# A change to a kernel

A Trainium2 kernel in raw Bass. Each change is traced through the code before it is run; then its result is given, and at the end why.

## The inputs

From the reference program:

~~~python
kernel_name = 'mk_decoder_postln_d1_seqx_r8_e1b203'
~~~

The reference program's inputs, by name, type and shape:

~~~text
x: float32 [1, 1024, 128]
ctx_1024: float32 [1, 6404, 128]
mask_SxS2_ik0: int32 [1024, 6404]
L0_attn_Wq: float32 [128, 128]
L0_attn_bq: float32 [128]
L0_attn_Wk: float32 [128, 8]
L0_attn_bk: float32 [8]
L0_attn_Wv: float32 [128, 8]
L0_attn_bv: float32 [8]
L0_attn_Wo: float32 [128, 128]
L0_attn_bo: float32 [128]
L0_xattn_Wq: float32 [128, 128]
L0_xattn_bq: float32 [128]
L0_xattn_Wk: float32 [128, 128]
L0_xattn_bk: float32 [128]
L0_xattn_Wv: float32 [128, 128]
L0_xattn_bv: float32 [128]
L0_xattn_Wo: float32 [128, 128]
L0_xattn_bo: float32 [128]
L0_ffn_router_w: float32 [8, 128]
L0_ffn_router_b: float32 [8]
L0_ffn_expert_w: float32 [8, 128, 128]
L0_ffn_expert_b: float32 [8, 128]
~~~

## The kernel

This version passes the check below. Parts that the changes do not touch are left out, as marked.

~~~python
from contextlib import ExitStack
from functools import partial
import concourse.bass as bass
from concourse import mybir
F32 = mybir.dt.float32
BF16 = mybir.dt.bfloat16
I32 = mybir.dt.int32
U8 = mybir.dt.uint8
ALU = mybir.AluOpType
ACT = mybir.ActivationFunctionType
AX = mybir.AxisListType
ds = bass.ds
P = 128
D = 128
Q = 1024
QT = Q // P
HEADS = 16
DH = D // HEADS
GH = 2
NG = HEADS // GH
KEYS = 6404
PAIR = 256
NP = -(-KEYS // PAIR)
KPAD = NP * PAIR
FRONT = KPAD - KEYS
NB = KPAD // P
SELF_PAIRS = Q // PAIR
MIN_PAIRS = 3
SPLIT = 3
SROWS = SPLIT * SPLIT * DH
PEN = SROWS
MAXROW = SROWS + 1
KR = MAXROW + SPLIT
CH = GH * PAIR // P
NBANK = GH * QT * PAIR // 512
E = 8
EPS = 1e-5
SCALE = float(DH) ** -0.5
PENALTY = -(2.0 ** 100)
VW = DH + 1
def decoder_layer(nc, t, out):
    ctx = ExitStack()
    with ctx:
        def sb(name, shape, dt=F32):
            return ctx.enter_context(nc.sbuf_tensor(name, shape, dt))
        def ps(name, shape):
            return ctx.enter_context(nc.psum_tensor(name, shape, F32))
        def sem(name):
            return ctx.enter_context(nc.semaphore(name))
        def dram(name, shape, dt):
            return nc.dram_tensor(name, shape, dt, kind="Internal").ap()
# ... lines 52 to 67 left out
        Kx = sb("Kx", [P, 3, GH, KPAD], BF16)
        prob = sb("prob", [P, CH, Q])
        Vs = sb("Vs", [P, Q // P, VW])
        Vx = sb("Vx", [P, NB, HEADS, VW])
        vst = sb("vst", [P, 2, GH, VW])
        real = sb("real", [P, NB])
        ctxs = sb("ctxs", [P, PAIR])
# ... lines 75 to 85 left out
        mxp = sb("mxp", [GH * QT, SPLIT, P], BF16)
        osb = sb("osb", [P, 512])
        rden = sb("rden", [P, 4, 2 * GH])
        attn = sb("attn", [P, QT, D])
# ... lines 90 to 105 left out
        coefT = sb("coefT", [E, P])
        qf, qr = prob[:, 0, :], prob[:, 1, :]
        qp = prob[:, 2:4, :].bitcast(BF16)[:, :, :].rearrange("p a q -> p (a q)")[:, 0:SPLIT * Q] \
            .rearrange("p (a q) -> p a q", a=SPLIT)
        aT = prob[:, 0, :]
        kp8 = [m_[0:DH, h * 4:h * 4 + 4, :].rearrange("p a b -> p (a b)") for m_, h in ((grow, 0), (grow, 1), (gcol, 0))]
        kf8 = gint[0:DH, 0:4, :].rearrange("p a b -> p (a b)").bitcast(F32)
# ... lines 113 to 123 left out
        ST = [ps(f"ST{n}", [P, Q]) for n in range(2)]
        SR = [ps(f"SR{n}", [P, 512]) for n in range(2)]
        O = ps("O", [P, 512])
        M = ps("M", [P, 512])
# ... lines 128 to 139 left out
        def S(name):
            return sems[name]
        block = ctx.enter_context(nc.Block())
        def kstack(a, g, rows, hh, start, size):
            if a == "s":
                return Kself[0:rows, ds(start, size)]
            return Kx[0:rows, g % 3, hh, ds(start, size)]
        def loop(eng, start, end):
            if isinstance(end, int):
                yield from range(start, end)
            else:
                with eng.Fori(start, end) as i:
                    yield i
        def at(eng, value):
            return value if isinstance(value, int) else eng.snap(value)
        def wait_count(eng, semaphore, value):
            eng.wait_ge(semaphore, value)
            eng.sem_inc(S("passed"), 1)
        def pe_attention(pe, a, n, n1, general):
            rows_r = SROWS if a == "s" else SROWS + 1
            def row_bank(g, U, i, j):
                pe.wait_ge(S(a + "_row_free"), U * NBANK + (j + 1))
                hh = j // (NBANK // GH)
                for r in range(2):
                    qt = 2 * (j % (NBANK // GH)) + r
                    o = SR[j % 2][:, r * PAIR:(r + 1) * PAIR]
                    mm = nc.tensor.matmul(o, Qs[0:rows_r, GH * g + hh, qt * P:(qt + 1) * P],
                                          kstack(a, g, rows_r, hh, i * PAIR, PAIR),
                                          start=True, stop=not general, skip_group_check=True)
                    if general:
                        mm = nc.tensor.matmul(o, penI[:, :], grow[:, qt, :], start=False, stop=True,
                                              skip_group_check=True)
                mm.then_inc(S(a + "_row_ready"), 1)
            def row_begin(U):
                if general:
                    pe.wait_ge(S("grow_ready"), U + 1)
            def row_end():
                if general:
                    pe.drain().then_inc(S("grow_free"), 1)
            def column(g, T, i, c):
                b, hh = c // GH, c % GH
                pe.wait_ge(S(a + "_exp"), T * CH + (c + 1))
                if general and c == 0:
                    pe.wait_ge(S("gcol_ready"), T + 1)
                for half in range(2):
                    mm = nc.tensor.matmul(ST[c % 2][:, half * 512:(half + 1) * 512],
                                          kstack(a, g, KR, hh, i * PAIR + b * P, P),
                                          Qs[0:KR, GH * g + hh, half * 512:(half + 1) * 512],
                                          start=True, stop=not general, skip_group_check=True)
                    if general:
                        for qt in range(4 * half, 4 * half + 4):
                            mm = nc.tensor.matmul(ST[c % 2][:, qt * P:(qt + 1) * P],
                                                  gcol[:, qt, b * P:(b + 1) * P], penI[:, :],
                                                  start=False, stop=(qt % 4 == 3),
                                                  skip_group_check=True)
                mm.then_inc(S(a + "_col_ready"), 1)
                if general and c == CH - 1:
                    pe.drain().then_inc(S("gcol_free"), 1)
            def values(T, i, b, back=0):
                pe.wait_ge(S(a + "_exp"), T * CH + (GH * b + GH + 2 - CH * back))
                if a == "x":
                    pe.wait_ge(S("v_staged"), T * 2 + (b + 1 - 2 * back))
                for hh in range(GH):
                    for half in range(2):
                        r = 32 * (2 * hh + half)
                        v = Vs[:, 2 * i + b, :] if a == "s" else vst[:, b, hh, :]
                        mm = nc.tensor.matmul(O[r:r + VW, :], v,
                                              prob[:, GH * b + hh, half * 512:(half + 1) * 512],
                                              start=False, stop=False, skip_group_check=True)
                mm.then_inc(S(a + "_pv"), 1)
            def clear_o(g):
                if g:
                    pe.wait_ge(S(a + "_o_copied"), g)
                nc.tensor.matmul(O[:, :], zrow[:, 0:P], zrow[:, :], start=True, stop=False,
                                 skip_group_check=True)
            def max_turn(g):
                pe.wait_ge(S(a + "_mx"), n1 * (g + 1))
                if g >= 2:
                    pe.wait_ge(S(a + "_normed"), g - 1)
                nc.tensor.transpose(M[0:GH * QT, 0:P], mx[:, g % 2, :], ident[:, :]) \
                    .then_inc(S(a + "_mx_turned"), 1)
            def o_turn(g):
                pe.wait_ge(S(a + "_o_copied"), g + 1)
                pe.wait_ge(S(a + "_mx_copied"), min(g + 2, NG))
                for t_ in range(4):
                    mm = nc.tensor.transpose(M[:, t_ * P:(t_ + 1) * P], osb[:, t_ * P:(t_ + 1) * P],
                                             ident[:, :])
                mm.then_inc(S(a + "_o_turned"), 1)
            def loaded(g):
                if a == "x":
                    pe.wait_ge(S(f"kx_in{g % 3}"), n * (4 * 16 * (g // 3 + 1)))
            loaded(0)
            row_begin(0)
            for j in range(NBANK):
                row_bank(0, 0, 0, j)
            row_end()
            for i in loop(pe, 1, n):
                row_begin(i)
                for j in range(NBANK):
                    row_bank(0, i, i, j)
                row_end()
            loaded(1)
            row_begin(n)
            for j in range(NBANK):
                row_bank(1, n, 0, j)
                if j == 1:
                    max_turn(0)
            row_end()
            for g in range(NG):
                rows = g + 1 < NG
                T0 = at(pe, n * g)
                pe.wait_ge(S(f"{a}_max_in{g % 2}"), 16 * SPLIT * (g // 2 + 1))
                U0 = at(pe, T0 + n + 1)
                if rows:
                    row_begin(U0)
                column(g, T0, 0, 0)
                if rows:
                    row_bank(g + 1, U0, 1, 0), row_bank(g + 1, U0, 1, 1)
                column(g, T0, 0, 1)
                if rows:
                    row_bank(g + 1, U0, 1, 2), row_bank(g + 1, U0, 1, 3)
                column(g, T0, 0, 2)
                clear_o(g)
                if rows:
                    row_bank(g + 1, U0, 1, 4), row_bank(g + 1, U0, 1, 5)
                if g:
                    o_turn(g - 1)
                column(g, T0, 0, 3)
                if rows:
                    row_bank(g + 1, U0, 1, 6), row_bank(g + 1, U0, 1, 7)
                    row_end()
                values(T0, 0, 0)
                for i in loop(pe, 1, n1):
                    T = at(pe, T0 + i)
                    U = at(pe, T + n + 1)
                    if rows:
                        row_begin(U)
                    column(g, T, i, 0)
                    if rows:
                        row_bank(g + 1, U, i + 1, 0), row_bank(g + 1, U, i + 1, 1)
                    column(g, T, i, 1)
                    if rows:
                        row_bank(g + 1, U, i + 1, 2), row_bank(g + 1, U, i + 1, 3)
                    values(T, i - 1 if a == "s" else None, 1, back=1)
                    column(g, T, i, 2)
                    if rows:
                        row_bank(g + 1, U, i + 1, 4), row_bank(g + 1, U, i + 1, 5)
                    column(g, T, i, 3)
                    if rows:
                        row_bank(g + 1, U, i + 1, 6), row_bank(g + 1, U, i + 1, 7)
                        row_end()
                    values(T, i, 0)
                more = g + 2 < NG
                T = at(pe, T0 + n1)
                U = at(pe, T + n + 1)
                if more:
                    loaded(g + 2)
                    row_begin(U)
                column(g, T, n1, 0)
                if more:
                    row_bank(g + 2, U, 0, 0), row_bank(g + 2, U, 0, 1)
                column(g, T, n1, 1)
                if rows:
                    max_turn(g + 1)
                values(T, n1 - 1 if a == "s" else None, 1, back=1)
                column(g, T, n1, 2)
                if more:
                    row_bank(g + 2, U, 0, 2), row_bank(g + 2, U, 0, 3)
                column(g, T, n1, 3)
                if more:
                    row_bank(g + 2, U, 0, 4), row_bank(g + 2, U, 0, 5)
                values(T, n1, 0)
                if more:
                    row_bank(g + 2, U, 0, 6), row_bank(g + 2, U, 0, 7)
                    row_end()
                values(T, n1, 1)
            o_turn(NG - 1)
        def act_attention(act, a, n):
            with act.Fori(0, n * NG) as T:
                for c in range(CH):
                    act.wait_ge(S(a + "_col_ready"), T * CH + (c + 1))
                    if c % GH == 0:
                        act.wait_ge(S(a + "_pv"), T * 2 + (c // GH + 1))
                    nc.scalar.activation(prob[:, c, :], ST[c % 2][:, :], ACT.Exp).then_inc(S(a + "_exp"), 1)
        def dve_attention(dve, a, n, n1):
            parts = [0]
            def row_max(g, U, j, first):
                dve.wait_ge(S(a + "_row_ready"), U * NBANK + (j + 1))
                o = mx[:, g % 2, 2 * j:2 * j + 2] if first else mxt[:, 2 * j:2 * j + 2]
                nc.vector.tensor_reduce(o, SR[j % 2][:, :].rearrange("p (r k) -> p r k", r=2), AX.X,
                                        ALU.max).then_inc(S(a + "_row_free"), 1)
            def row_later(g, U, updates):
                for j in range(NBANK):
                    row_max(g, U, j, False)
                dve.wait_ge(S(a + "_row_free"), U * NBANK + (NBANK + 2))
                nc.vector.tensor_tensor(mx[:, g % 2, :], mx[:, g % 2, :], mxt[:, :], ALU.max) \
                    .then_inc(S(a + "_mx"), 1)
                (dve.wait_ge if a == "s" else partial(wait_count, dve))(S(a + "_mx"), updates)
            def split_max(g):
                def chain(ins):
                    parts[0] += 1
                    ins.then_inc(S(a + "_mx_chain"), 1)
                    dve.wait_ge(S(a + "_mx_chain"), parts[0])
                dve.wait_ge(S(a + "_mx_turned"), g + 1)
                if g:
                    dve.wait_ge(S(f"{a}_max_in{(g - 1) % 2}"), 16 * SPLIT * ((g - 1) // 2 + 1))
                nc.vector.tensor_scalar(negm[:, :], M[0:GH * QT, 0:P], -1.0, None, ALU.mult) \
                    .then_inc(S(a + "_mx_copied"), 1)
                dve.wait_ge(S(a + "_mx_copied"), g + 1)
                chain(nc.vector.tensor_copy(mxp[:, 0, :], negm[:, :]))
                chain(nc.vector.tensor_tensor(negr[:, :], negm[:, :], mxp[:, 0, :], ALU.subtract))
                chain(nc.vector.tensor_copy(mxp[:, 1, :], negr[:, :]))
                chain(nc.vector.tensor_tensor(negm[:, :], negr[:, :], mxp[:, 1, :], ALU.subtract))
                nc.vector.tensor_copy(mxp[:, 2, :], negm[:, :]).then_inc(S(a + "_mx_parts"), 1)
                dve.wait_ge(S(a + "_mx_parts"), g + 1)
            def copy_o(g):
                dve.wait_ge(S(a + "_pv"), n * (2 * (g + 1)) + 2)
                nc.vector.tensor_copy(osb[:, :], O[:, :]).then_inc(S(a + "_o_copied"), 1)
            def normalise(g):
                dve.wait_ge(S(a + "_o_turned"), g + 1)
                o = M[:, :].rearrange("p (t h f r) -> p t h f r", t=4, h=GH, f=2)
                nc.vector.reciprocal(rden[:, :, :], M[:, :].rearrange("p (t s r) -> p t s r", t=4, s=4)
                                     [:, :, :, DH]).then_inc(S(a + "_rden"), 1)
                dve.wait_ge(S(a + "_rden"), g + 1)
                rd = rden[:, :, :].rearrange("p t (h f) -> p t h f", h=GH)
                for hh in range(GH):
                    for half in range(2):
                        h0 = (GH * g + hh) * DH
                        ins = nc.vector.tensor_tensor(
                            attn[:, 4 * half:4 * half + 4, h0:h0 + DH], o[:, :, hh, half, 0:DH],
                            rd[:, :, hh, half].unsqueeze(2).to_broadcast([P, 4, DH]), ALU.mult)
                ins.then_inc(S(a + "_normed"), 1)
            dve.sem_inc(S(a + "_row_free"), 2)
            for j in range(NBANK):
                row_max(0, 0, j, True)
            for i in loop(dve, 1, n):
                row_later(0, i, i)
            for j in range(NBANK):
                row_max(1, n, j, True)
                if j == 1:
                    split_max(0)
            for g in range(NG):
                T0 = at(dve, n * g)
                done = at(dve, n1 * (g + 1))
                if g:
                    copy_o(g - 1)
                if g + 1 < NG:
                    row_later(g + 1, at(dve, T0 + n + 1), done + 1)
                if g:
                    normalise(g - 1)
                if g + 1 < NG:
                    for i in loop(dve, 1, n1):
                        row_later(g + 1, at(dve, T0 + n + 1 + i), done + 1 + i)
                    U = at(dve, T0 + n + n)
                    for j in range(NBANK):
                        if g + 2 < NG:
                            row_max(g + 2, U, j, True)
                        if j == 1:
                            split_max(g + 1)
            copy_o(NG - 1)
            normalise(NG - 1)
        def sp_max_rows(sp, a, g):
            sp.wait_ge(S(a + "_mx_parts"), g + 1)
            for k in range(SPLIT):
                sp.dma_start(Qs[MAXROW + k:MAXROW + k + 1, GH * g:GH * (g + 1), :]
                             .rearrange("o h (t f) -> o (h t) f", f=P),
                             mxp[:, k, :]).then_inc(S(f"{a}_max_in{g % 2}"), 16)
        def split3(e, src, rest, parts, chain):
            chain(e.tensor_copy(parts[0], src))
            chain(e.tensor_tensor(rest, src, parts[0], ALU.subtract))
            chain(e.tensor_copy(parts[1], rest))
            chain(e.tensor_tensor(src, rest, parts[1], ALU.subtract))
            chain(e.tensor_copy(parts[2], src))
        def chainer(eng, name):
            n_ = [0]
            def chain(ins):
                n_[0] += 1
                ins.then_inc(S(name), 1)
                eng.wait_ge(S(name), n_[0])
            return chain
        @block.sync
        def _(sp):
            def load(dst, src, name):
                sp.dma_start(dst, src).then_inc(S(name), 16)
# ... lines 424 to 447 left out
            def stack_q(a):
                base = {"s": 0, "x": 1}[a]
                for k in range(SPLIT):
                    sp.wait_ge(S(a + "_q_parts"), 2 * k + 1)
                    load(qd[k], qp[:, k, :], "q_out")
                sp.wait_ge(S("q_out"), 48 * (base + 1))
                for k in range(SPLIT):
                    for b in range(SPLIT):
                        r = (k * SPLIT + b) * DH
                        load(Qs[r:r + DH, :, :], qd[k].rearrange("(h d) q -> d h q", d=DH), a + "_q_in")
# ... lines 458 to 462 left out
            for k in range(SPLIT):
                load(Kself[k * SPLIT * DH:(k + 1) * SPLIT * DH, :], ksd[:, :], "k_in")
            for g in range(NG):
                sp_max_rows(sp, "s", g)
            sp.wait_ge(S("steered"), 1)
# ... lines 468 to 470 left out
            load(tail[0, :].rearrange("(a b) -> a b", a=NB), penr[:, :], "krow")
            with sp.Fori(0, n) as i:
                p = sp.snap(nc.s_assert_within(p0 + i, 0, NP - 1))
                wait_count(sp, S("x_v_ready"), i)
# ... lines 475 to 482 left out
            def load_k(g):
                if g >= 3:
                    wait_count(sp, S("x_pv"), n * (2 * (g - 2)) + 2)
                with sp.Fori(0, n) as i:
                    p = sp.snap(nc.s_assert_within(p0 + i, 0, NP - 1))
                    for k in range(SPLIT):
# ... lines 489 to 496 left out
            for g in range(3):
                load_k(g)
            for g in range(NG):
                sp_max_rows(sp, "x", g)
                if g >= 1 and g + 2 < NG:
                    load_k(g + 2)
            sp.wait_ge(S("x_normed"), NG)
            load(bo[:, :], t["bo_x"].rearrange("(o f) -> o f", o=1).to_broadcast([P, D]), "bo2")
            load(we, t["we"].rearrange("d (e o) -> d e o", e=E), "bo2")
# ... lines 506 to 510 left out
        def _(pool):
# ... lines 512 to 527 left out
            split3(g_, kf8, kr8, [kp8[b] for b in range(SPLIT)], ch)
            half = KPAD // 4
            def load_mask(q):
                if q >= 2:
                    pool.wait_ge(S("mask_used"), 4 * (q - 1))
                pool.dma_start(maskI[q % 2], t["mask"][q * P:(q + 1) * P, :]).then_inc(S(f"mask_in{q % 2}"), 16)
            load_mask(0)
            load_mask(1)
            for q in range(QT):
                pool.wait_ge(S(f"mask_in{q % 2}"), 16 * (q // 2 + 1))
                dst = acc8 if q == 0 else dead8
                for c in range(4):
                    w = slice(c * half, (c + 1) * half)
                    g_.tensor_scalar(dst[:, w], maskI[q % 2][:, w], 0.0, None, ALU.is_equal) \
                        .then_inc(S("mask_used"), 1)
                pool.wait_ge(S("mask_used"), 4 * (q + 1))
# ... lines 544 to 559 left out
                def ch(ins):
                    k[0] += 1
                    ins.then_inc(S("x_k_parts"), 1)
                    wait_count(pool, S("x_k_parts"), c5 + k[0])
                split3(g_, kf[:, :], kr[:, :], [kp[:, b, :] for b in range(SPLIT)], ch)
            def stage_v(g, T, i, b):
                wait_count(pool, S("x_pv"), T * 2 + (b + 1))
                g_.tensor_copy(vst[:, b, :, :], Vx[:, ds(i * 2 + b, 1), GH * g:GH * (g + 1), :]
                               .rearrange("p o h d -> p (o h) d")).then_inc(S("v_staged"), 1)
            def gen_fetch(dst, view, U, i):
                wait_count(pool, S(view + "_free"), U + 1)
                pool.dma_start(gint[:, :, :], t["mask"].rearrange("(t p) k -> p t k", p=P)
                               [:, :, ds(i * PAIR, PAIR)]).then_inc(S(view + "_in"), 16)
                wait_count(pool, S(view + "_in"), U * 16 + 16)
                g_.tensor_scalar(dst[:, :, :], gint[:, :, :], 0.0, None, ALU.is_equal) \
                    .then_inc(S(view + "_ready"), 1)
                wait_count(pool, S(view + "_ready"), U + 1)
            def stream(gen):
                if gen:
# ... lines 579 to 582 left out
                    gen_fetch(grow, "grow", n, 0)
                def step(g, T, i, gr, ir):
                    if gen:
                        gen_fetch(gcol, "gcol", T, i)
                        if gr < NG:
                            gen_fetch(grow, "grow", pool.snap(T + n + 1), ir)
                    stage_v(g, T, i, 0)
                    stage_v(g, T, i, 1)
                for g in range(NG):
                    T0 = at(pool, n * g)
                    with pool.Fori(0, n1) as i:
                        step(g, pool.snap(T0 + i), i, g + 1, i + 1)
                    step(g, pool.snap(T0 + n1), n1, g + 2, 0)
            wait_count(pool, S("vx_made"), n * 4)
            with pool.If(general == 1):
                stream(True)
            with pool.Else():
                stream(False)
        def layer_norm(dve, a, chain):
            for q in range(QT):
                dve.wait_ge(S(a + "_res"), q + 1)
                chain(nc.vector.bn_stats(stat[:, q, :], x[:, q, :]))
                nc.vector.bn_aggr(mv[:, q, :], stat[:, q, :]).then_inc(S(a + "_var"), 1)
            dve.wait_ge(S(a + "_std"), 1)
            chain(nc.vector.reciprocal(rstd[:, :], rstd[:, :]))
        @block.vector
        def _(dve):
            v = nc.vector
            ch = chainer(dve, "dve_chain")
            v.memset(Kself[64:96, :], 1.0).then_inc(S("cst"), 1)
            v.memset(Qs[64:96, :, :], 1.0).then_inc(S("cst"), 1)
            v.memset(Vs[:, :, :], 1.0).then_inc(S("vs_ones"), 1)
            def scaled_q(a, bq):
                dve.wait_ge(S(a + "_q_ready"), 1)
                dve.wait_ge(S("in_x" if a == "s" else "in_w"), 16 * (7 if a == "s" else 14))
                ch(v.tensor_scalar(qf, ST[0][:, :], bq[:, 0:1], SCALE, ALU.add, ALU.mult))
                n_ = [0]
                def c2(ins):
                    n_[0] += 1
                    ins.then_inc(S(a + "_q_parts"), 1)
                    dve.wait_ge(S(a + "_q_parts"), n_[0])
                split3(v, qf, qr, [qp[:, b, :] for b in range(SPLIT)], c2)
            dve.wait_ge(S("s_k_ready"), 1)
            v.tensor_scalar(kf8, ST[1][0:DH, :], bk_s[:, 0:1], None, ALU.add).then_inc(S("s_k_ev"), 1)
            scaled_q("s", bq_s)
            dve.wait_ge(S("s_v_ready"), 1)
            dve.wait_ge(S("vs_ones"), 1)
            v.tensor_tensor(Vs[:, :, 0:DH], M[:, 0:QT * DH].rearrange("p (b d) -> p b d", d=DH),
                            bv_s[:, :].unsqueeze(1).to_broadcast([P, QT, DH]), ALU.add) \
                .then_inc(S("vs_made"), 1)
# ... lines 633 to 650 left out
            ch(v.tensor_copy(cnt[:, :], M[:, 0:NB]))
            ch(v.tensor_scalar(lp[:, 0:NB], cnt[:, :], float(Q), None, ALU.is_lt))
            v.scalar_tensor_tensor(out=lp[:, NB:2 * NB], in0=cnt[:, :], scalar=0.0, in1=lp[:, 0:NB],
                                   op0=ALU.is_gt, op1=ALU.mult).then_inc(S("flags"), 1)
            dve.wait_ge(S("flag_sums"), 1)
            ch(v.tensor_reduce(sm[:, 0, :], M[:, 64:64 + NB].rearrange("p (k b) -> p k b", b=2), AX.X, ALU.max))
            ch(v.tensor_reduce(sc1[:, 1:2], M[:, 64 + NB:64 + 2 * NB], AX.X, ALU.max))
            ch(v.tensor_scalar(sm[:, 0, :], sm[:, 0, :], 0.0, None, ALU.is_gt))
            dve.wait_ge(S("in_w"), 16 * 14)
            ch(v.tensor_tensor(sm[:, 1, :], sm[:, 0, :], down[:, :], ALU.mult))
            ch(v.tensor_reduce(sc1[:, 2:3], sm[:, 1, :], AX.X, ALU.max))
            ch(v.tensor_scalar(sc1[:, 3:4], sc1[:, 2:3], 0.0, None, ALU.is_equal))
            ch(v.tensor_scalar(sc1[:, 4:5], sc1[:, 1:2], 0.0, None, ALU.is_gt))
            ch(v.tensor_tensor(sc1[:, 5:6], sc1[:, 3:4], sc1[:, 4:5], ALU.max))
            ch(v.tensor_scalar(sc1[:, 6:7], sc1[:, 5:6], float(NP), None, ALU.mult))
            ch(v.tensor_tensor(sc1[:, 6:7], sc1[:, 6:7], sc1[:, 2:3], ALU.max))
            ch(v.tensor_scalar(sc1[:, 6:7], sc1[:, 6:7], float(MIN_PAIRS), None, ALU.max))
            ch(v.tensor_scalar(sc1[:, 7:8], sc1[:, 6:7], -1.0, float(NP), ALU.mult, ALU.add))
            ch(v.tensor_copy(steer[0:1, 0:1], sc1[0:1, 7:8]))
            ch(v.tensor_copy(steer[0:1, 1:2], sc1[0:1, 6:7]))
            ch(v.tensor_scalar(steer[0:1, 3:4], sc1[0:1, 6:7], -1.0, None, ALU.add))
            v.tensor_copy(steer[0:1, 2:3], sc1[0:1, 5:6]).then_inc(S("steered"), 1)
            ch(v.tensor_scalar(sc1[:, 0:1], sc1[:, 5:6], -PENALTY, PENALTY, ALU.mult, ALU.add))
# ... lines 674 to 676 left out
            n = dve.snap(dve.value_load(steer[0:1, 1:2], min_val=MIN_PAIRS, max_val=NP))
            n1 = dve.snap(dve.value_load(steer[0:1, 3:4], min_val=MIN_PAIRS - 1, max_val=NP - 1))
            p0 = dve.snap(dve.value_load(steer[0:1, 0:1], min_val=0, max_val=NP - MIN_PAIRS))
            with dve.Fori(0, n) as i:
                dve.wait_ge(S("x_k_ready"), i + 1)
                dve.wait_ge(S("x_k_parts"), i * 5)
                v.tensor_scalar(kf[:, :], ST[0][:, 0:PAIR], bk_x[:, 0:1], None, ALU.add).then_inc(S("x_k_ev"), 1)
                dve.wait_ge(S("x_v_ready"), i + 1)
                for b in range(2):
# ... lines 686 to 690 left out
                    v.tensor_scalar(dst[:, :, 0:DH], vf[:, b, :].rearrange("p (h d) -> p h d", d=DH),
                                    real[:, ds(blk, 1)], None, ALU.mult).then_inc(S("vx_made"), 1)
                    v.tensor_copy(dst[:, :, DH:DH + 1], real[:, ds(blk, 1)].unsqueeze(1)
                                  .to_broadcast([P, HEADS, 1])).then_inc(S("vx_made"), 1)
                dve.wait_ge(S("vx_made"), i * 4 + 4)
            project_out("s")
            scaled_q("x", bq_x)
            dve_attention(dve, "x", n, n1)
            project_out("x")
            dve.wait_ge(S("logits"), 1)
            L = M[:, 0:QT * E].rearrange("p (t e) -> p t e", e=E)
            def bc(a):
                return a.unsqueeze(2).to_broadcast([P, QT, E])
# ... lines 704 to 718 left out
                v.tensor_copy(coefT[:, :], M[0:E, 128:128 + P]).then_inc(S("coefT_copied"), 1)
                dve.wait_ge(S("y_all"), q + 1)
                dve.wait_ge(S("y_bias"), q + 1)
                ch(v.tensor_tensor(x[:, q, :], x[:, q, :], M[:, 256:256 + D], ALU.add))
                for e in range(E):
                    ins = v.scalar_tensor_tensor(out=x[:, q, :], in0=ST[q % 2][:, e * D:(e + 1) * D],
                                                 scalar=lg[:, 5, q, e:e + 1], in1=x[:, q, :],
                                                 op0=ALU.mult, op1=ALU.add)
                    if e + 1 < E:
                        ch(ins)
                ins.then_inc(S("f_res"), 1)
            layer_norm(dve, "f", ch)
            for q in range(QT):
                v.tensor_scalar(attn[:, q, :], x[:, q, :], mv[:, q, 0:1], rstd[:, q:q + 1],
                                ALU.subtract, ALU.mult).then_inc(S("out_done"), 1)
        @block.scalar
        def _(act):
            def std(a):
                act.wait_ge(S(a + "_var"), QT)
                act.wait_ge(S("cst"), 8)
                nc.scalar.activation(rstd[:, :], mv[:, :, 1], ACT.Sqrt, bias=eps[:, 0:1]).then_inc(S(a + "_std"), 1)
            act.sem_inc(S("s_exp"), 2)
            act_attention(act, "s", SELF_PAIRS)
            std("s")
            act.wait_ge(S("steered"), 1)
            n = act.snap(act.value_load(steer[0:1, 1:2], min_val=MIN_PAIRS, max_val=NP))
            act.sem_inc(S("x_exp"), 2)
            act_attention(act, "x", n)
            std("x")
            act.wait_ge(S("shifted"), 1)
            nc.scalar.activation(lg[:, 2], lg[:, 1], ACT.Exp).then_inc(S("router_exp"), 1)
            std("f")
        @block.tensor
        def _(pe):
            mmul = nc.tensor.matmul
            pe.wait_ge(S("in_x"), 16 * 7)
            for h in range(2):
                mm = mmul(ST[1][0:DH, h * 512:(h + 1) * 512], wk_s[:, :], xT[:, h * 512:(h + 1) * 512],
                          start=True, stop=True)
            mm.then_inc(S("s_k_ready"), 1)
            def project_q(a, w):
                for h in range(2):
                    mm = mmul(ST[0][:, h * 512:(h + 1) * 512], w[:, :], xT[:, h * 512:(h + 1) * 512],
                              start=True, stop=True)
                mm.then_inc(S(a + "_q_ready"), 1)
            project_q("s", wq_s)
            for b in range(Q // P):
                mm = mmul(M[:, b * DH:(b + 1) * DH], xT[:, b * P:(b + 1) * P], wv_s[:, :], start=True, stop=True)
            mm.then_inc(S("s_v_ready"), 1)
            pe.wait_ge(S("cst"), 8)
            pe.wait_ge(S("in_w"), 16 * 14)
# ... lines 770 to 775 left out
            pe.sem_inc(S("s_pv"), 2)
            pe_attention(pe, "s", SELF_PAIRS, SELF_PAIRS - 1, False)
            pe.wait_ge(S("s_normed"), NG)
            pe.wait_ge(S("mask_counts"), 1)
            for j in range(NB):
                mm = mmul(M[:, j:j + 1], acc[:, j * P:(j + 1) * P], ones[:, 0:1], start=True, stop=True)
            mm.then_inc(S("counted"), 1)
            pe.wait_ge(S("flags"), 1)
            mmul(M[:, 64:64 + 2 * NB], ones[:, :], lp[:, :], start=True, stop=True)
            nc.tensor.transpose(M[0:NB, 192:192 + P], cnt[:, :], ident[:, :]).then_inc(S("flag_sums"), 1)
            pe.wait_ge(S("steered"), 1)
            n = pe.snap(pe.value_load(steer[0:1, 1:2], min_val=MIN_PAIRS, max_val=NP))
            n1 = pe.snap(pe.value_load(steer[0:1, 3:4], min_val=MIN_PAIRS - 1, max_val=NP - 1))
            general = pe.snap(pe.value_load(steer[0:1, 2:3], min_val=0, max_val=1))
            with pe.Fori(0, n) as i:
                pe.wait_ge(S("ctx_in"), i * 16 + 16)
                pe.wait_ge(S("vx_made"), i * 4)
                mmul(ST[0][:, 0:PAIR], wk_x[:, :], ctxs[:, :], start=True, stop=True).then_inc(S("x_k_ready"), 1)
                for b in range(2):
                    mm = mmul(ST[1][:, b * D:(b + 1) * D], ctxs[:, b * P:(b + 1) * P], wv_x[:, :],
                              start=True, stop=True)
                mm.then_inc(S("x_v_ready"), 1)
            def project_out(a, w):
                pe.wait_ge(S(a + "_normed"), NG)
                if a == "s":
                    pe.wait_ge(S("vx_made"), n * 4)
                for q in range(QT):
                    mm = nc.tensor.transpose(ST[0][:, q * P:(q + 1) * P], attn[:, q, :], ident[:, :])
                mm.then_inc(S(a + "_aT"), 1)
                pe.wait_ge(S(a + "_aT_copied"), 1)
                for q in range(QT):
                    mm = mmul(ST[1][:, q * D:(q + 1) * D], aT[:, q * P:(q + 1) * P], w[:, :], start=True, stop=True)
                    if q % 4 == 3:
                        mm.then_inc(S(a + "_y"), 1)
                pe.wait_ge(S(a + "_x"), QT)
                for q in range(QT):
                    mm = nc.tensor.transpose(ST[0][:, q * P:(q + 1) * P], x[:, q, :], ident[:, :])
                mm.then_inc(S(a + "_xT"), 1)
                pe.wait_ge(S(a + "_xT_copied"), 1)
            project_out("s", wo_s)
# ... lines 816 to 818 left out
            pe.sem_inc(S("x_pv"), 2)
            with pe.If(general == 1):
                pe_attention(pe, "x", n, n1, True)
            with pe.Else():
                pe_attention(pe, "x", n, n1, False)
            project_out("x", wo_x)
            for q in range(QT):
                mm = mmul(M[:, q * E:(q + 1) * E], xT[:, q * P:(q + 1) * P], wr[:, :], start=True, stop=True)
            mm.then_inc(S("logits"), 1)
            pe.wait_ge(S("bo2"), 32)
            for q in range(QT):
                if q >= 2:
                    pe.wait_ge(S("f_res"), q - 1)
                for h in range(2):
                    mm = mmul(ST[q % 2][:, h * 512:(h + 1) * 512], xT[:, q * P:(q + 1) * P],
                              we[:, 4 * h:4 * h + 4, :].rearrange("p e o -> p (e o)"), start=True, stop=True)
                mm.then_inc(S("y_all"), 1)
                pe.wait_ge(S("coef"), 1)
                if q:
                    pe.wait_ge(S("f_res"), q)
                nc.tensor.transpose(M[0:E, 128:128 + P], lg[:, 5, q, :], ident[:, :]).then_inc(S("coefT"), 1)
                pe.wait_ge(S("coefT_copied"), q + 1)
                mmul(M[:, 256:256 + D], coefT[:, :], be[:, :], start=True, stop=True).then_inc(S("y_bias"), 1)
def kernel(**inputs):
    import numpy as np
    import concourse.bacc as bacc
    from concourse.bass_utils import run_bass_kernel_spmd
    a = {k: np.asarray(v) for k, v in inputs.items()}
# ... lines 847 to 858 left out
    }
    nc = bacc.Bacc("TRN2", target_bir_lowering=False, num_devices=1)
    arrays, t = {}, {}
    for name, v in laid.items():
        v = np.ascontiguousarray(v)
        arrays["in_" + name] = v
        t[name] = nc.dram_tensor("in_" + name, v.shape, mybir.dt.from_np(v.dtype), kind="ExternalInput").ap()
    out = nc.dram_tensor("out_0", (Q, D), F32, kind="ExternalOutput").ap()
# ... lines 867 to 870 left out
~~~

## The check

Each version is built for the chip and then run in the instruction-level simulator with its race detector on. The run must end, and the outputs must be finite and agree with the reference within bounds. A version can fail by a data race, a semaphore race, a deadlock, NaN or inf, wrong values, a read of memory that it has not written, or a refusal by the build. The simulator fills memory that was never written with NaN and refuses most reads of bytes that still belong to an earlier tile. The race detector takes semaphore waits and drains, with what follows from them, as order. Queue order serves between TensorE's matmuls and transposes, except in the row-tile case below; on another engine it does not order a compute instruction's write after an earlier compute instruction's read, whatever the distance. It also counts as data races, when nothing orders them, two engines on one PSUM bank and 32-partition quadrant, reads included; two matmuls from different row tiles of one tiling mode into one bank and quadrant; and two Pool instructions in which different Q7 cores both read or both write the same 16 partitions, the cores being counted from each operand's start partition. A wait on an engine's compute instruction covers its earlier compute instructions. Most reads of SBUF or PSUM bytes last written under another tensor's name are refused, padding included.

## Change 1, to the kernel above

~~~diff
--- before.py
+++ after.py
@@ -195,18 +195,18 @@
                 mm.then_inc(S(a + "_col_ready"), 1)
                 if general and c == CH - 1:
                     pe.drain().then_inc(S("gcol_free"), 1)
-            def values(T, i, b, back=0):
-                pe.wait_ge(S(a + "_exp"), T * CH + (GH * b + GH + 2 - CH * back))
-                if a == "x":
+            def values(T, i, b, hh, back=0):
+                pe.wait_ge(S(a + "_exp"), T * CH + (GH * b + hh + 3 - CH * back))
+                if a == "x" and hh == 0:
                     pe.wait_ge(S("v_staged"), T * 2 + (b + 1 - 2 * back))
-                for hh in range(GH):
-                    for half in range(2):
-                        r = 32 * (2 * hh + half)
-                        v = Vs[:, 2 * i + b, :] if a == "s" else vst[:, b, hh, :]
-                        mm = nc.tensor.matmul(O[r:r + VW, :], v,
-                                              prob[:, GH * b + hh, half * 512:(half + 1) * 512],
-                                              start=False, stop=False, skip_group_check=True)
-                mm.then_inc(S(a + "_pv"), 1)
+                for half in range(2):
+                    r = 32 * (2 * hh + half)
+                    v = Vs[:, 2 * i + b, :] if a == "s" else vst[:, b, hh, :]
+                    mm = nc.tensor.matmul(O[r:r + VW, :], v,
+                                          prob[:, GH * b + hh, half * 512:(half + 1) * 512],
+                                          start=False, stop=False, skip_group_check=True)
+                if hh == GH - 1:
+                    mm.then_inc(S(a + "_pv"), 1)
             def clear_o(g):
                 if g:
                     pe.wait_ge(S(a + "_o_copied"), g)
@@ -214,6 +214,8 @@
                                  skip_group_check=True)
             def max_turn(g):
                 pe.wait_ge(S(a + "_mx"), n1 * (g + 1))
+                if g:
+                    pe.wait_ge(S(a + "_mx_copied"), g)
                 if g >= 2:
                     pe.wait_ge(S(a + "_normed"), g - 1)
                 nc.tensor.transpose(M[0:GH * QT, 0:P], mx[:, g % 2, :], ident[:, :]) \
@@ -245,82 +247,67 @@
                 if j == 1:
                     max_turn(0)
             row_end()
+            def step(g, T, i, rg, ri, first=False, last=False):
+                U = at(pe, T + n + 1) if rg < NG else None
+                def rows(j):
+                    if rg < NG:
+                        row_bank(rg, U, ri, j)
+                def before(hh):
+                    if not (first and g == 0):
+                        values(T, (i - 1) % n if a == "s" else None, 1, hh, back=1)
+                if rg < NG:
+                    row_begin(U)
+                rows(0)
+                if first:
+                    before(0), rows(1), before(1), rows(2)
+                    pe.wait_ge(S(f"{a}_max_in{g % 2}"), 16 * SPLIT * (g // 2 + 1))
+                    column(g, T, i, 0), rows(3), column(g, T, i, 1)
+                else:
+                    column(g, T, i, 0), rows(1), before(0), rows(2)
+                    if last and g + 1 < NG:
+                        max_turn(g + 1)
+                    column(g, T, i, 1), rows(3), before(1)
+                rows(4), column(g, T, i, 2)
+                if first:
+                    clear_o(g)
+                rows(5), values(T, i, 0, 0), rows(6)
+                if first and g:
+                    o_turn(g - 1)
+                column(g, T, i, 3), rows(7)
+                if rg < NG:
+                    row_end()
+                values(T, i, 0, 1)
             for g in range(NG):
-                rows = g + 1 < NG
                 T0 = at(pe, n * g)
-                pe.wait_ge(S(f"{a}_max_in{g % 2}"), 16 * SPLIT * (g // 2 + 1))
-                U0 = at(pe, T0 + n + 1)
-                if rows:
-                    row_begin(U0)
-                column(g, T0, 0, 0)
-                if rows:
-                    row_bank(g + 1, U0, 1, 0), row_bank(g + 1, U0, 1, 1)
-                column(g, T0, 0, 1)
-                if rows:
-                    row_bank(g + 1, U0, 1, 2), row_bank(g + 1, U0, 1, 3)
-                column(g, T0, 0, 2)
-                clear_o(g)
-                if rows:
-                    row_bank(g + 1, U0, 1, 4), row_bank(g + 1, U0, 1, 5)
-                if g:
-                    o_turn(g - 1)
-                column(g, T0, 0, 3)
-                if rows:
-                    row_bank(g + 1, U0, 1, 6), row_bank(g + 1, U0, 1, 7)
-                    row_end()
-                values(T0, 0, 0)
+                step(g, T0, 0, g + 1, 1, first=True)
                 for i in loop(pe, 1, n1):
-                    T = at(pe, T0 + i)
-                    U = at(pe, T + n + 1)
-                    if rows:
-                        row_begin(U)
-                    column(g, T, i, 0)
-                    if rows:
-                        row_bank(g + 1, U, i + 1, 0), row_bank(g + 1, U, i + 1, 1)
-                    column(g, T, i, 1)
-                    if rows:
-                        row_bank(g + 1, U, i + 1, 2), row_bank(g + 1, U, i + 1, 3)
-                    values(T, i - 1 if a == "s" else None, 1, back=1)
-                    column(g, T, i, 2)
-                    if rows:
-                        row_bank(g + 1, U, i + 1, 4), row_bank(g + 1, U, i + 1, 5)
-                    column(g, T, i, 3)
-                    if rows:
-                        row_bank(g + 1, U, i + 1, 6), row_bank(g + 1, U, i + 1, 7)
-                        row_end()
-                    values(T, i, 0)
-                more = g + 2 < NG
-                T = at(pe, T0 + n1)
-                U = at(pe, T + n + 1)
-                if more:
+                    step(g, at(pe, T0 + i), i, g + 1, i + 1)
+                if g + 2 < NG:
                     loaded(g + 2)
-                    row_begin(U)
-                column(g, T, n1, 0)
-                if more:
-                    row_bank(g + 2, U, 0, 0), row_bank(g + 2, U, 0, 1)
-                column(g, T, n1, 1)
-                if rows:
-                    max_turn(g + 1)
-                values(T, n1 - 1 if a == "s" else None, 1, back=1)
-                column(g, T, n1, 2)
-                if more:
-                    row_bank(g + 2, U, 0, 2), row_bank(g + 2, U, 0, 3)
-                column(g, T, n1, 3)
-                if more:
-                    row_bank(g + 2, U, 0, 4), row_bank(g + 2, U, 0, 5)
-                values(T, n1, 0)
-                if more:
-                    row_bank(g + 2, U, 0, 6), row_bank(g + 2, U, 0, 7)
-                    row_end()
-                values(T, n1, 1)
+                step(g, at(pe, T0 + n1), n1, g + 2, 0, last=True)
+            for hh in range(GH):
+                values(at(pe, n * NG), n1 if a == "s" else None, 1, hh, back=1)
             o_turn(NG - 1)
         def act_attention(act, a, n):
-            with act.Fori(0, n * NG) as T:
+            def step(T):
                 for c in range(CH):
                     act.wait_ge(S(a + "_col_ready"), T * CH + (c + 1))
                     if c % GH == 0:
                         act.wait_ge(S(a + "_pv"), T * 2 + (c // GH + 1))
                     nc.scalar.activation(prob[:, c, :], ST[c % 2][:, :], ACT.Exp).then_inc(S(a + "_exp"), 1)
+            def copy_o(g):
+                act.wait_ge(S(a + "_pv"), n * (2 * (g + 1)) + 2)
+                if g:
+                    act.wait_ge(S(a + "_o_turned"), g)
+                nc.scalar.copy(osb[:, :], O[:, :]).then_inc(S(a + "_o_copied"), 1)
+            for g in range(NG):
+                T0 = at(act, n * g)
+                if g:
+                    copy_o(g - 1)
+                step(T0)
+                with act.Fori(1, n) as i:
+                    step(at(act, T0 + i))
+            copy_o(NG - 1)
         def dve_attention(dve, a, n, n1):
             parts = [0]
             def row_max(g, U, j, first):
@@ -352,9 +339,6 @@
                 chain(nc.vector.tensor_tensor(negm[:, :], negr[:, :], mxp[:, 1, :], ALU.subtract))
                 nc.vector.tensor_copy(mxp[:, 2, :], negm[:, :]).then_inc(S(a + "_mx_parts"), 1)
                 dve.wait_ge(S(a + "_mx_parts"), g + 1)
-            def copy_o(g):
-                dve.wait_ge(S(a + "_pv"), n * (2 * (g + 1)) + 2)
-                nc.vector.tensor_copy(osb[:, :], O[:, :]).then_inc(S(a + "_o_copied"), 1)
             def normalise(g):
                 dve.wait_ge(S(a + "_o_turned"), g + 1)
                 o = M[:, :].rearrange("p (t h f r) -> p t h f r", t=4, h=GH, f=2)
@@ -381,8 +365,6 @@
             for g in range(NG):
                 T0 = at(dve, n * g)
                 done = at(dve, n1 * (g + 1))
-                if g:
-                    copy_o(g - 1)
                 if g + 1 < NG:
                     row_later(g + 1, at(dve, T0 + n + 1), done + 1)
                 if g:
@@ -394,9 +376,8 @@
                     for j in range(NBANK):
                         if g + 2 < NG:
                             row_max(g + 2, U, j, True)
-                        if j == 1:
+                        if j == 2:
                             split_max(g + 1)
-            copy_o(NG - 1)
             normalise(NG - 1)
         def sp_max_rows(sp, a, g):
             sp.wait_ge(S(a + "_mx_parts"), g + 1)
@@ -737,11 +718,13 @@
                 act.wait_ge(S(a + "_var"), QT)
                 act.wait_ge(S("cst"), 8)
                 nc.scalar.activation(rstd[:, :], mv[:, :, 1], ACT.Sqrt, bias=eps[:, 0:1]).then_inc(S(a + "_std"), 1)
+            act.preload_act_table(ACT.Exp)
             act.sem_inc(S("s_exp"), 2)
             act_attention(act, "s", SELF_PAIRS)
             std("s")
             act.wait_ge(S("steered"), 1)
             n = act.snap(act.value_load(steer[0:1, 1:2], min_val=MIN_PAIRS, max_val=NP))
+            act.preload_act_table(ACT.Exp)
             act.sem_inc(S("x_exp"), 2)
             act_attention(act, "x", n)
             std("x")
~~~

### Trace

1. The diff, hunk by hunk:
   - `values` is split per `hh`. The `_exp` target becomes `GH*b + hh + 3`, and `_pv` rises only at `hh == GH-1`. It touches prob, Vs/vst and O.
   - `max_turn` gains a wait on `_mx_copied`, which concerns M.
   - The PE group loop becomes `step`. The last `values(.,1)` of a group moves into the next group's first step. It touches ST, SR, O, M and the counts T and U.
   - `act_attention` takes over `copy_o`, O to osb, with `_o_copied` now raised by ScalarE, plus a wait on `_o_turned`.
   - DVE loses `copy_o` in three places, and `split_max` moves from `j == 1` to `j == 2`.
   - ACT gains two `preload_act_table` calls.

2. `_exp` targets. The semaphore starts at 2, so after channel c of trip T it reads 4T+c+3. `values(T,i,b,hh)` waits 4T+2b+hh+3, exactly channel 2b+hh. With `back=1`, b=1 it waits 4T+hh+1, which is 4(T-1)+(2+hh)+3. Both are exact. `column` waits 4T+c+1, the exp of channel c-2 (for c=0, channel 2 of T-1), so ST[c%2] is free.

3. `_pv` also starts at 2. After `values(T,.,b,1)` it reads 2T+b+3. ACT, before channel 2b of trip T, wants 2T+b+1, which is `values(T-1,.,b,1)`. The single increment sits on the later half, and the Trainium skill's TensorE page says matmuls complete in program order, so hh=0 is covered as well. For x, `v_staged` is awaited only at hh=0; hh=1 follows on the same queue without a restage, since the Pool restages only on `x_pv`.

4. Does the moved last `values` hang anything? Take s with n=4, g=1, T0=4. PE runs `rows(0), before(0), rows(1), before(1), rows(2)`; `before(1)` brings `_pv` to 10. ACT's `copy_o(0)` waits n*2+2 = 10, after its exps of T=3, then enters `step(4)`. Column 2 waits exp 19, which is channel 0 of T=4; ACT produces it after the copy, and columns 0 and 1 were issued earlier. `clear_o(1)` waits `_o_copied` >= 1. No cycle appears. For g=0 `before` is skipped, and the loop after the groups issues the final pair with T=n*NG, `i=n1`. Index `(0-1)%4 = 3` picks the last pair of Vs.

5. Middle trip, x general. PE `row_begin(U)` needs Pool step T to have done gcol and grow. Pool gets there after `stage_v(T-1,.,1)`, waiting `x_pv` 2T, which `before(1)` of PE step T-1 supplies. `gcol_free` comes from column 3 of T-1. This closes. Parts of `stream` and `load_k` are left out; the printed `load_k(G)` wait, `n*(2*(G-2))+2`, is met by `before(1)` in the first step of group G-2, ahead of `loaded(G)` in that group's last step.

6. Row pipeline with `split_max` at j=2. PE in the last step issues `rows(0), rows(1), rows(2)`, then `max_turn(g+1)`. DVE does row_max 0 to 2 before waiting for `_mx_turned`. `rows(4)` needs row_max 2 and `rows(5)` needs row_max 3, which runs after `split_max`. `split_max` waits only on the issued transpose and an older DMA. It progresses.

7. O and osb. ACT's copy reads O after `_pv`; `clear_o` waits `_o_copied`. The osb rewrite in `copy_o(g)` waits `_o_turned >= g`, the completion of `o_turn(g-1)`. ScalarE may read PSUM and write SBUF, and all 128 rows of O were cleared by the zero matmul. How the builder treats `preload_act_table` is not shown and the Trainium skill does not say; nothing printed counts against it.

8. What else did the removed DVE `copy_o` carry? Its increment followed `normalise` of the previous group on DVE. In the old code `copy_o(NG-1)` came after `normalise(NG-2)`, so PE's wait `_o_copied >= NG` in `o_turn(NG-1)` also covered DVE's reads of M. The increment now comes from ScalarE, which waits only on `_col_ready`, `_pv` and `_o_turned`, all PE counts. Question: is M still protected before each `o_turn`?

9. For g up to NG-2: `o_turn(g)` follows `max_turn(g+1)` on PE, which waits `if g >= 2: pe.wait_ge(S(a + "_normed"), g - 1)`, that is `_normed >= g` with its argument g+1. That means `normalise(g-1)` is done. `o_turn(6)` follows `max_turn(7)`, with `_normed >= 6`, so `normalise(5)` is covered.

10. For g=7, NG=8: no `max_turn(8)` exists. PE after `o_turn(6)` (first step of group 7) runs columns and values only, since rg is 8 or 9 and every row is skipped. Its waits are `_exp` (ACT), `_max_in1` (a DMA from the earlier `split_max(7)`), for x also `v_staged` and `gcol_ready` (Pool, which waits on PE and its own DMA), then `_o_copied >= 8` (ACT) and `_mx_copied >= 8`. The last was raised in `split_max(7)` during DVE's g=6 iteration, before `normalise(6)` at g=7. Nothing reaches `_normed` 7.

11. So `normalise(6)` reads `M[:, :]` in the reciprocal and four `tensor_tensor` ops after `_o_turned >= 7`, while `o_turn(7)` writes `M[:, t_*P:(t_+1)*P]` with no order to those reads. That is the same PSUM bank, all four quadrants, TensorE write against VectorE read. The two may be far apart in time, but no semaphore chain joins them.

12. A second effect at the same place: `normalise(7)` rewrites rden after `normalise(6)`'s reads of rden. DVE waits `_o_turned >= 8`, which no longer implies `_normed >= 7`, so this write after read on DVE has only queue order. For earlier g, the chain of step 9 orders it.

13. Other M accesses: `max_turn(G)` against `split_max(G-1)`'s read is closed by the new `_mx_copied` wait; `o_turn(g-1)` against `split_max(g)`'s read by `_mx_copied >= g+1`. mx and mxt keep their `_mx_turned` and `_mx` waits.

14. Weighing: counts and values hold, and no cycle was found. The missing order at the last group of the self attention holds on every schedule, because it depends on which semaphores are waited for rather than on timing. The forecast is a data race on M between `o_turn(NG-1)` and `normalise(NG-2)`, with rden beside it; the results would probably be right numerically.

Verdict before the run: it fails with a data race (chance of passing: 6 in 100).

### Result

The version failed with a data race.

~~~text
PsumBankConflict: PSUM bank conflict (core 0): PE WRITE(M) and the earlier DVE READ(M) both use PSUM bank 7, partitions 0-31, and nothing orders them: the earlier instruction is DVE instruction #374 and engine PE is only synchronized with DVE instructions through #369.
Prior Instruction I-3295 : DVE TensorTensor out=[dt.float32@attn_set+616:[[1024, 128], [128, 4], [1, 8]]] in=[dt.float32@M_set+96:[[512, 128], [128, 4], [1, 8]], dt.float32@rden_set+3:[[16, 128], [4, 4], [0, 8]]] op=AluOpType.mult  update:S[s_normed]++1
Current Instruction I-7624 :  PE Matmult wait:S[s_mx_copied]>=8 out=[dt.float32@M_set:[[512, 128], [1, 128]]] in=[dt.float32@ident_set:[[128, 128], [1, 128]], dt.float32@osb_set:[[512, 128], [1, 128]]] start_tensor_calc=True stop_tensor_calc=True is_transpose=True tile_size=(128, 128) tile_position=(0, 0) 
~~~

## Trying a fix

Steps 10 and 11 found it: `s_mx_copied>=8` marks `o_turn(7)`, whose write meets the earlier `s_normed` multiply of `normalise(6)` in PSUM bank 7. Waiting in `o_turn` for `_normed >= g` restores that order and, through `_o_turned`, cures step 12's rden overlap, in both attentions.

~~~diff
--- before.py
+++ after.py
@@ -224,4 +224,6 @@
                 pe.wait_ge(S(a + "_o_copied"), g + 1)
                 pe.wait_ge(S(a + "_mx_copied"), min(g + 2, NG))
+                if g:
+                    pe.wait_ge(S(a + "_normed"), g)
                 for t_ in range(4):
                     mm = nc.tensor.transpose(M[:, t_ * P:(t_ + 1) * P], osb[:, t_ * P:(t_ + 1) * P],
~~~

`o_turn(7)` now waits for `_normed >= 7`, raised by the last read of `normalise(6)`, which itself needs only `o_turn(6)`; no cycle arises. For g from 1 to 6, `max_turn(g + 1)` already waited for the same count. The next increment needs `o_turn(g)`, so the wait has no semaphore race. The cross attention, with its longer trips and partly unprinted loads, never ran to its end and is the remaining risk. Chance of passing: 87 in 100.

The patched version passed the check.

The pass confirms the added order; it was not run on a chip. The patch cures the fault and gives up only an overlap of `o_turn(7)` with `normalise(6)`. Waiting for `_normed` in ScalarE's `copy_o` would also serve. "`s_mx_copied>=8` marks `o_turn(7)`" is too strong: `min(g + 2, NG)` gives 8 for `o_turn(6)` too. "needs only `o_turn(6)`" is also false: `normalise(6)` follows `split_max(7)` on DVE, with its DMA wait.

## Why change 1 failed

The check's rule decides: two engines on one PSUM bank and quadrant need an order. The Trainium skill's PSUM page calls such a collision a hardware error that the chip does not arbitrate. Before the change, DVE's own program order before its `_o_copied` increment gave that order. On a chip the remaining columns and values of group 7 likely separate the two in time, but nothing guarantees it; not run.

The trace in hindsight. The forecast before the first run was right, and by the true cause, which steps 8 to 11 hold. A recount of the `_exp`, `_pv` and row figures agrees with the code. One detail of step 10 is misplaced: PE waits for `_max_in1` before column 0 of that first step, so before `o_turn(6)`, not after it; the finding is unchanged.

Step 12's rden hazard is also real under the check's rule for DVE. The patched version does not have it: `_normed` >= 7 precedes `o_turn(7)`, whose `_o_turned` 8 gates `normalise(7)`. The pass also settles, for the build and the simulator, the doubt about `preload_act_table` in step 7. Step 5 rests partly on left-out lines of `stream` and `load_k`. The cross attention shares the mended line; the passing run does not show which value of `general` it took.

To carry over. When a semaphore's increment moves to another engine, list what the old engine had finished before raising it, and check each waiter for that lost order, especially in the last loop trip where a neighbouring wait such as the one in `max_turn` no longer occurs.
